# A change to a kernel

A Trainium2 kernel in raw Bass. Each change is traced through the code before it is run; then its result is given, and at the end why.

## The inputs

From the reference program:

~~~python
kernel_name = 'mk_xattn_ffn_d4_seqx_r8_e6ba6d'
~~~

The reference program's inputs, by name, type and shape:

~~~text
x: float32 [4, 256, 128]
ctx_1024: float32 [4, 512, 128]
mask_BxS2_bk0: bool [4, 512]
mask_1x1xSxS2_bk0: bool [1, 1, 256, 512]
mask_BxS2_bf1: bool [4, 512]
L0_xattn_g1: float32 [128]
L0_xattn_b1: float32 [128]
L0_xattn_g2: float32 [128]
L0_xattn_b2: float32 [128]
L0_xattn_Wq: float32 [128, 1024]
L0_xattn_Wkv: float32 [128, 2048]
L0_xattn_Wout: float32 [1024, 128]
L0_ffn_Wg: float32 [128, 8]
L0_ffn_Ws1: float32 [128, 256]
L0_ffn_Ws3: float32 [128, 256]
L0_ffn_Ws2: float32 [256, 128]
L0_ffn_We1: float32 [8, 128, 256]
L0_ffn_We3: float32 [8, 128, 256]
L0_ffn_We2: float32 [8, 256, 128]
L1_xattn_Wq: float32 [128, 128]
L1_xattn_Wk: float32 [128, 128]
L1_xattn_Wv: float32 [128, 128]
L1_xattn_Wo: float32 [128, 128]
L1_xattn_bo: float32 [128]
L1_ffn_routing_W: float32 [8, 128]
L1_ffn_expert_bias: float32 [8]
L1_ffn_sW1: float32 [128, 64]
L1_ffn_sb1: float32 [64]
L1_ffn_sW2: float32 [64, 128]
L1_ffn_sb2: float32 [128]
L1_ffn_rW1: float32 [8, 128, 64]
L1_ffn_rb1: float32 [8, 64]
L1_ffn_rW2: float32 [8, 64, 128]
L1_ffn_rb2: float32 [8, 128]
L2_xattn_Wq: float32 [128, 128]
L2_ffn_W1: float32 [8, 128, 512]
L2_ffn_b1: float32 [8, 512]
L2_ffn_W2: float32 [8, 512, 128]
L2_ffn_b2: float32 [8, 128]
L2_ffn_gate_W: float32 [128, 8]
L2_ffn_shared_W: float32 [128, 128]
L2_ffn_shared_b: float32 [128]
L2_ffn_gamma: float32 [128]
L2_ffn_beta: float32 [128]
L3_xattn_Wq: float32 [128, 128]
L3_xattn_bq: float32 [128]
L3_xattn_Wk: float32 [128, 128]
L3_xattn_bk: float32 [128]
L3_xattn_Wv: float32 [128, 128]
L3_xattn_bv: float32 [128]
L3_xattn_Wo: float32 [128, 128]
L3_xattn_bo: float32 [128]
L3_ffn_gate_w: float32 [128, 4]
L3_ffn_gate_b: float32 [4]
L3_ffn_sw1: float32 [2, 128, 512]
L3_ffn_sb1: float32 [2, 512]
L3_ffn_sw2: float32 [2, 512, 128]
L3_ffn_sb2: float32 [2, 128]
L3_ffn_rw1: float32 [4, 128, 512]
L3_ffn_rb1: float32 [4, 512]
L3_ffn_rw2: float32 [4, 512, 128]
L3_ffn_rb2: float32 [4, 128]
~~~

## The kernel

This version passes the check below. Parts that the changes do not touch are left out, as marked.

~~~python
from contextlib import ExitStack
import concourse.bass as bass
from concourse import mybir
ALU = mybir.AluOpType
ACT = mybir.ActivationFunctionType
F32 = mybir.dt.float32
F32R = mybir.dt.float32r
U8 = mybir.dt.uint8
AX_X = mybir.AxisListType.X
AX_XY = mybir.AxisListType.XY
P = 128
D = 128
EPS = 1e-5
FAR = 1e30
NEVER = 3.0e38
HEADS = 16
MOE = {
# ... lines 18 to 24 left out
def build(nc, a, out):
    B, S, _ = a["x"].shape
    S2 = a["ctx_1024"].shape[1]
    NT, CT = S // P, S2 // P
    KV0 = S2 + S
    HALF = HEADS // 2
    ATT = {
# ... lines 32 to 35 left out
    with ExitStack() as ctx:
        def sb(name, shape, dt=F32):
            return ctx.enter_context(nc.sbuf_tensor(name, shape, dt))
        wq0 = sb("wq0", [P, 1024])
        wkv0 = sb("wkv0", [P, 2048])
        wo0 = sb("wo0", [P, HALF, D])
        wqkv = {t: sb("wqkv_" + t, [P, 3, D]) for t in ("a1", "a3")}
        wo_pad = {t: sb("wo_pad_" + t, [P, 4, D]) for t in ("a1", "a3")}
        wq2 = sb("wq2", [P, D])
        w_up = {"f1": sb("up_f1", [P, 10, 64])}
        w_dn = {"f1": sb("dn_f1", [P, 10, D])}
        big = sb("big", [P, 2 * 8 * 512])
        w_up["f0"] = big[:, 0:9 * 512].rearrange("p (e j f) -> p e j f", e=9, j=2)
        w_dn["f0"] = big[:, 9 * 512:9 * 768].rearrange("p (e c o) -> p e c o", e=9, c=2)
        w_up["f2"] = w_up["f3"] = big_up = big[:, 0:4096].rearrange("p (e f) -> p e f", e=8)
        w_dn["f2"] = w_dn["f3"] = big_dn = big[:, 4096:8192].rearrange("p (e c o) -> p e c o", e=8, c=4)
        w_shared2 = sb("w_shared2", [P, D])
        w_gate = {t: sb("gate_" + t, [P, MOE[t]["routed"]]) for t in MOE}
        b_gate = {"f1": sb("bgate_f1", [P, 8]), "f3": sb("bgate_f3", [P, 4])}
        b_up = {"f1": sb("bup_f1", [P, 5]), "f2": sb("bup_f2", [P, 32]), "f3": sb("bup_f3", [P, 24])}
        b_dn = {"f1": sb("bdn_f1", [9, D]), "f2": sb("bdn_f2", [8, D]), "f3": sb("bdn_f3", [6, D])}
        gb0 = sb("gb0", [P, 4])
        split = sb("split", [P, 2])
        lane8 = sb("lane8", [P, 4])
        bqk3 = sb("bqk3", [P, 2, 4])
# ... lines 61 to 66 stand in the diff
        neg_half = sb("neg_half", [P, 6])
        pos_half = sb("pos_half", [P, 2, 8])
        bias1 = sb("bias1", [P, NT, S2])
        bias2 = sb("bias2", [P, NT, S])
        mask1_u8 = sb("mask1_u8", [P, NT, S2], U8)
        tok = sb("tok", [P, 2, CT + NT, D])
        X = tok[:, :, CT:CT + NT, :]
        nrm = sb("nrm", [P, CT + NT, D])
        stats = sb("stats", [P, CT + NT, 6])
        mv = sb("mv", [P, CT + NT, 2])
        var_eps = sb("var_eps", [P, CT + NT])
        rstd = sb("rstd", [P, CT + NT])
        ctxT = sb("ctxT", [P, 2, S2])
        kvT = sb("kvT", [P, KV0])
        xnT = sb("xnT", [P, 2, S])
        mask_u8 = sb("mask_u8", [P, 2, 2, S2], U8)
        bias0 = sb("bias0", [P, KV0])
# ... lines 84 to 91 left out
        vals = sb("vals", [P, 6, 1024])
# ... lines 93 to 111 left out
        acc = o_raw[:, 0, :].rearrange("p (k d) -> p k d", d=D)
        gl = sb("gl", [P, 2, NT, D])
# ... lines 114 to 117 left out
        ps = ctx.enter_context(nc.psum_tensor("ps", [P, 8, 512], F32))
        def sem(name):
            return ctx.enter_context(nc.semaphore(name))
        w_early, w_rest, w_out = sem("w_early"), sem("w_rest"), sem("w_out")
# ... lines 122 to 130 stand in the diff
                                                "turned", "pt_dve", "y")]
                if t != "a2":
                    names += [t + "_" + n for n in ("pt_act", "av", "o_raw", "linv", "r", "oT",
                                                    "qm_act")]
            else:
                names += [t + "_" + n for n in ("logits", "logit", "r_act", "comb", "up", "act", "down", "y_used")]
                names += ["f0_h"] if t == "f0" else [t + "_" + n for n in ("combT", "combT_sb", "b2", "r_mid")]
        names += ["f1_r_pool", "f2_sh", "f2_gl", "f2_e_stats", "f2_e_rstd"]
        s = {n: sem(n) for n in names}
        nums = sorted(x.num for x in s.values())
        assert nums == list(range(nums[0], nums[0] + len(nums)))
        block = ctx.enter_context(nc.Block())
        def unit(t, u):
            c, rest = divmod(u, NT * ATT[t]["hpc"])
            qt, j = divmod(rest, ATT[t]["hpc"])
# ... lines 146 to 154 left out
        def before(t, r, name):
            once = {"stats": NT, "rstd": 1, "normed": NT, "xT": NT, "xnT": 1, "x_done": NT}[name]
            more = {"stats": CT + NT, "rstd": 1, "normed": CT + NT, "xT": CT, "xnT": 1}.get(name, 0)
            return once * nth(t, r) + more * min(nth(t, r), 2)
# ... lines 159 to 183 left out
        def proj_out(t, j):
            if t == "a0":
# ... lines 186 to 189 left out
                return vals[:, k, 512 * half:512 * half + 512], ps[:, j % 6, :]
# ... lines 191 to 194 left out
        def expert_groups(t):
            e, n = MOE[t]["routed"], MOE[t]["shared"]
            if t == "f1":
# ... lines 198 to 200 left out
            return sum(len(x) for x in groups[:g])
        def down_before(t, u):
            return first_of(expert_groups(t), (u - 8) // MOE[t]["chunks"] + 1)
        def iteration_end(eng, me):
# ... lines 205 to 274 stand in the diff
                for r in range(2):
                    one = bass.ds(2 * i + r, 1)
                    load(tok[:, r, 0:CT, :], a["ctx_1024"][one].rearrange("o (t p) d -> p (o t) d", p=P))
                    load(X[:, r], a["x"][one].rearrange("o (t p) d -> p (o t) d", p=P))
                    load(mask_u8[:, r, 0, :], a["mask0"][one, :].broadcast_to([P, S2]))
                    load(mask_u8[:, r, 1, :], a["mask3"][one, :].broadcast_to([P, S2]))
                    load(ctxT[:, r, :], a["ctxT"][one].rearrange("o d s -> d (o s)"))
                def load_big(which, dst, src):
                    sp.dma_start(dst, src).then_inc(s[which], 16)
                load_big("big0_loaded", w_up["f0"][:, 8, 0, :], a["L0_ffn_Ws1"])
                load_big("big0_loaded", w_up["f0"][:, 8, 1, :], a["L0_ffn_Ws3"])
                load_big("big0_loaded", w_dn["f0"][:, 8], a["L0_ffn_Ws2"].rearrange("(c p) o -> p c o", p=P))
                load_big("big0_loaded", w_up["f0"][:, 0:8, 0, :], a["L0_ffn_We1"].rearrange("e d f -> d e f"))
                load_big("big0_loaded", w_up["f0"][:, 0:8, 1, :], a["L0_ffn_We3"].rearrange("e d f -> d e f"))
                for e in range(8):
                    load_big("big0_loaded", w_dn["f0"][:, e], a["L0_ffn_We2"][e].rearrange("(c p) o -> p c o", p=P))
                sp.wait_ge(s["x_done"], before("f0", 1, "x_done") + NT)
                for e in range(0, 8, 4):
                    load_big("big2_loaded", big_up[:, e:e + 4, :], a["L2_ffn_W1"][e:e + 4].rearrange("e d f -> d e f"))
                    load_big("big2_loaded", big_dn[:, e:e + 4], a["L2_ffn_W2"][e:e + 4].rearrange("e (c p) o -> p e c o", p=P))
                sp.wait_ge(s["x_done"], before("f2", 1, "x_done") + NT)
                load_big("big3_loaded", big_up[:, 0:4, :], a["L3_ffn_rw1"].rearrange("e d f -> d e f"))
                load_big("big3_loaded", big_up[:, 4:6, :], a["L3_ffn_sw1"].rearrange("e d f -> d e f"))
                load_big("big3_loaded", big_dn[:, 0:4], a["L3_ffn_rw2"].rearrange("e (c p) o -> p e c o", p=P))
                load_big("big3_loaded", big_dn[:, 4:6], a["L3_ffn_sw2"].rearrange("e (c p) o -> p e c o", p=P))
                for r in range(2):
                    sp.wait_ge(s["x_done"], before("f3", r, "x_done") + NT)
                    sp.dma_start(out[bass.ds(2 * i + r, 1)].rearrange("o (t p) d -> p (o t) d", p=P), X[:, r]) \
                        .then_inc(s["stored"], 16)
                sp.wait_ge(s["stored"], 32)
                sp.wait_ge(s["ended"], 4)
                sp.sem_clear(range(nums[0], nums[-1] + 1))
                for e in go:
# ... lines 308 to 328 stand in the diff
            for c0, n, w in ((0, 2, 64), (2, HEADS, 8)):
# ... lines 330 to 336 stand in the diff
                                        channel_multiplier=-1).then_inc(consts_ready, 1)
            with pool.Fori(0, B // 2):
                def root(mean_var, tmp, dst, signal):
                    nc.gpsimd.tensor_scalar(tmp, mean_var[:, :, 1], EPS, None, ALU.add).then_inc(s["pool_step"], 1)
                    n_pool[0] += 1
                    pool.wait_ge(s["pool_step"], n_pool[0])
                    nc.gpsimd.tensor_tensor(dst, tmp, neg_half[:, 0:tmp.shape[1]], ALU.pow).then_inc(signal, 1)
                n_pool = [0]
                def ready_next(t, r):
                    n = before(t, r, "stats")
                    if t == "a0":
                        pool.wait_ge(s["stats"], n + CT + NT)
                        root(mv[:], var_eps[:], rstd[:], s["rstd"])
                        n += CT + NT
                    pool.wait_ge(s["stats"], n + NT)
                    root(mv[:, CT:CT + NT, :], var_eps[:, CT:CT + NT], rstd[:, CT:CT + NT], s["rstd"])
                    if t == "f1":
                        pool.wait_ge(s["f1_r_mid"], since(t, r, "r_mid") + 1)
                        nc.gpsimd.tensor_tensor(rt[3][:], rt[2][:], pos_half[:], ALU.pow).then_inc(s["f1_r_pool"], 1)
                ready_next(*RUNS[0])
                for n, (t, r) in enumerate(RUNS):
                    if (t, r) == ("f0", 0):
                        pool.wait_ge(s["x_done"], before(t, r, "x_done"))
                        nc.gpsimd.memset(vals_pad, 0.0).then_inc(s["vals_zeroed"], 1)
                    if n + 1 < len(RUNS):
                        ready_next(*RUNS[n + 1])
                    if t == "f2":
                        pool.wait_ge(s["f2_e_stats"], since(t, r, "e_stats") * NT + NT)
                        root(end_mv[:], end_var[:], end_rstd[:], s["f2_e_rstd"])
                iteration_end(pool, "pool")
        @block.tensor
# ... lines 368 to 380 stand in the diff
                    for k in range(CT):
                        pe.wait_ge(s["normed"], ready + k + 1)
                        tr(ps[:, 7, P * k:P * k + P], nrm[:, k, :], ident[:]).then_inc(s["xT"], 1)
                    ready += CT + NT
                    pe.wait_ge(s["xnT"], seen + 1)
                for k in range(NT):
                    pe.wait_ge(s["normed"], ready + k + 1)
                    tr(ps[:, 7, P * k:P * k + P], nrm[:, CT + k, :], ident[:]).then_inc(s["xT"], 1)
            def route(t, r):
                if t[0] == "a":
                    return
                pe.wait_ge(s["xnT"], before(t, r, "xnT") + 1)
                for k in range(NT):
                    m = mm(ps[:, 7, 8 * k:8 * k + MOE[t]["routed"]], xnT[:, r, P * k:P * k + P], w_gate[t][:],
                           start=True, stop=True)
                if t == "f2":
                    for k in range(NT):
                        m = mm(ps[:, 7, S + P * k:S + P * k + P], xnT[:, r, P * k:P * k + P], w_shared2[:],
                               start=True, stop=True)
                m.then_inc(s[t + "_logits"], 1)
            def projections(t, r):
                for j, (n, lhsT, rhs) in enumerate(proj_jobs(t, r)):
# ... lines 403 to 406 left out
                    mm(ps[:, j % 6, 0:n], lhsT, rhs, start=True, stop=True).then_inc(s[t + "_proj"], 1)
            def stacked_projections(t, r):
                for g in range(4):
                    if g == 2:
                        pe.wait_ge(s["x_done"], before(t, r, "x_done"))
                    for w, rhs in ((1, ctxT[:, r, :]), (0, xnT[:, r, :])):
# ... lines 413 to 420 left out
            def q_projection(t, r):
                if nth(t, r):
                    pe.wait_ge(s["x_done"], before(t, r, "x_done"))
# ... lines 424 to 428 left out
            def attention(t, r, after):
# ... lines 430 to 469 left out
                def av(g):
# ... lines 471 to 473 left out
                    if g == 0:
                        if t == "a0":
                            pe.wait_ge(s[t + "_qm"], since(t, r, "qm") + HEADS // 2)
                            pe.wait_ge(s[t + "_qm_act"], since(t, r, "qm_act") + HEADS // 2)
# ... lines 478 to 503 left out
                wo = wo0 if t == "a0" else wo_pad[t]
# ... lines 505 to 510 left out
            def attention2(r, after):
                t = "a2"
                pe.wait_ge(s["x_done"], before(t, r, "x_done"))
                mm(ps[:, 0, 0:S], wq2[:], ctxT[:, r, 0:S], start=True, stop=True).then_inc(s[t + "_proj"], 1)
# ... lines 515 to 517 left out
                mm(ps[:, 6, 0:S], wq2[:], xnT[:, r, :], start=True, stop=True).then_inc(s[t + "_qproj"], 1)
# ... lines 519 to 537 left out
            def mixture(t, r, after):
                cfg = MOE[t]
                ne, nch = cfg["routed"] + cfg["shared"], cfg["chunks"]
                if t == "f2":
                    pe.wait_ge(s["big2_loaded"], N_BIG)
                if t == "f3":
                    pe.wait_ge(s["big3_loaded"], N_BIG)
                groups = expert_groups(t)
                units = [(g, c) for g in range(len(groups)) for c in range(nch)]
                def up(u):
                    g, c = units[u]
                    if u >= 4:
                        pe.wait_ge(s[t + ("_h" if t == "f0" else "_act")], since(t, r, "up") + u - 3)
# ... lines 551 to 561 left out
                def down(g):
                    pe.wait_ge(s[t + ("_h" if t == "f0" else "_act")], since(t, r, "up") + nch * (g + 1))
                    for i, e in enumerate(groups[g]):
# ... lines 565 to 567 left out
                        elif r == 1 and t == "f0":
                            pe.wait_ge(s["x_done"], before(t, r, "x_done"))
# ... lines 570 to 578 left out
                def biases():
                    pe.wait_ge(s["x_done"], before(t, r, "x_done"))
                    pe.wait_ge(s[t + "_comb"], since(t, r, "comb") + 1)
                    for k in range(NT):
                        m = tr(ps[0:ne, 6, P * k:P * k + P], comb[:, r, k, 0:ne], ident[:])
                    m.then_inc(s[t + "_combT"], 1)
                    pe.wait_ge(s[t + "_combT_sb"], since(t, r, "combT_sb") + 1)
                    for k in range(NT):
                        m = mm(ps[:, 6, P * k:P * k + P], combT[0:ne, P * k:P * k + P], b_dn[t][:], start=True, stop=True)
# ... lines 588 to 590 left out
                for g in range(len(groups)):
                    for u in range(nch * (g + 1), min(nch * (g + 2), len(units))):
                        up(u)
                    down(g)
                    if g == 1 and t != "f0":
# ... lines 596 to 601 stand in the diff
                turn_x(*RUNS[0])
                for n, (t, r) in enumerate(RUNS):
                    after = RUNS[n + 1] if n + 1 < len(RUNS) else None
                    if n and RUNS[n - 1][0][0] == "f" and t[0] == "a":
# ... lines 606 to 612 stand in the diff
                    pe.wait_ge(s["xnT"], before(t, r, "xnT") + (2 if t == "a0" else 1))
                    if t == "a2":
# ... lines 615 to 620 stand in the diff
                        stacked_projections(t, r)
                    attention(t, r, after)
                iteration_end(pe, "pe")
# ... lines 624 to 629 stand in the diff
                U = HEADS * NT
                def exps(u):
                    act.wait_ge(s[t + "_biased"], since(t, r, "biased") + u + 1)
                    p = prob[:, u % 4, 0:nk]
# ... lines 634 to 649 left out
                for i in range(U + 7):
# ... lines 651 to 660 left out
                    if after and i == (U + 4 if after[0] == "f1" else 27):
                        ready_router(*after)
            def stacked(t, g, keys):
                j = 1 if keys else 0
                dst, src = (kst if keys else qst)[:, g, :], stack_out(g, keys)
                if t == "a3":
                    ins = f(dst, src, ACT.Identity, bias=bqk3_split[:, j, g:g + 1], scale=split[:, j:j + 1])
                else:
                    ins = f(dst, src, ACT.Copy, scale=split[:, j:j + 1])
                ins.then_inc(s[t + "_ev_act"], 1)
            def stacked_queries(t, r, h):
                act.wait_ge(s[t + "_ev_dve"], since(t, r, "ev_dve") + 2 * (h // 4) + 2)
                f(qst_m[:, h, :], qst[:, h // 4, :], ACT.Copy, scale=lane8[:, h % 4:h % 4 + 1]) \
                    .then_inc(s[t + "_qm_act"], 1)
# ... lines 675 to 681 stand in the diff
                    f(kvT[:, S2:KV0], ps[:, 7, 0:S], ACT.Identity, bias=gb0[:, 3:4], scale=gb0[:, 2:3]) \
                        .then_inc(s["xnT"], 1)
                    return
                act.wait_ge(s["xT"], n + NT)
                nc.scalar.copy(xnT[:, r, :], ps[:, 7, 0:S]).then_inc(s["xnT"], 1)
            def ready_router(t, r):
                if t == "f0":
                    act.wait_ge(s[t + "_logit"], since(t, r, "logit") + 1)
                    f(rt[1][:], logit[:], ACT.Exp, scale=-1.0).then_inc(s[t + "_r_act"], 1)
                elif t == "f1":
# ... lines 692 to 700 left out
                if t == "f2":
                    act.wait_ge(s["f2_sh"], since("f2", r, "sh") + 1)
                    f(gl[:, r], gl[:, r], ACT.Gelu).then_inc(s["f2_gl"], 1)
            def mixture(t, r, after):
                groups, nch = expert_groups(t), MOE[t]["chunks"]
                for u in range(len(groups) * nch):
# ... lines 707 to 720 left out
                    col = e // 2 if t == "f1" else e * nch + c
                    f(h, ps[:, u % 4, 0:S], {"f1": ACT.Silu, "f2": ACT.Gelu, "f3": ACT.Relu}[t],
                      bias=b_up[t][:, col:col + 1]).then_inc(s[t + "_act"], 1)
                if after and t == "f1":
                    ready_router(*after)
            with act.Fori(0, B // 2):
                ready_tokens(*RUNS[0])
                for n, (t, r) in enumerate(RUNS):
# ... lines 729 to 732 left out
                    if t == "a2":
                        act.wait_ge(s[t + "_proj"], since(t, r, "proj") + 1 + NT)
                        nc.scalar.copy(vals[:, 2, 0:S], ps[:, 1, 0:S]).then_inc(s[t + "_ev_act"], 1)
                    elif t == "a0":
                        nj = len(proj_jobs(t))
                        for j in range(1, nj, 2):
                            act.wait_ge(s[t + "_proj"], since(t, r, "proj") + j + 1)
                            dst, src = proj_out(t, j)
                            nc.scalar.copy(dst, src).then_inc(s[t + "_ev_act"], 1)
# ... lines 742 to 757 left out
                    else:
# ... lines 759 to 763 left out
                        if t == "a1":
                            act.wait_ge(s["vals_zeroed"], 1)
                        act.wait_ge(s[t + "_proj"], since(t, r, "proj") + 9)
                        nc.scalar.copy(vals_pad[:, :, :, 0:8], ps[:, 4, :].rearrange("p (k h i) -> p k h i", k=CT, i=8)) \
                            .then_inc(s[t + "_ev_act"], 1)
                        attention(t, r, after)
                iteration_end(act, "act")
# ... lines 771 to 792 stand in the diff
                ins.then_inc(s["dve_step"], 1)
                dve.wait_ge(s["dve_step"], step[0])
            def spread(src, lo, hi):
                for k in range(lo, hi):
                    ins = v.bn_stats(stats[:, k, :], src[:, k, :])
                link(ins)
                for k in range(lo, hi):
                    v.bn_aggr(mv[:, k, :], stats[:, k, :]).then_inc(s["stats"], 1)
            def normed(src, lo, hi, n_rstd):
                dve.wait_ge(s["rstd"], n_rstd)
                for k in range(lo, hi):
                    v.tensor_scalar(nrm[:, k, :], src[:, k, :], mv[:, k, 0:1], rstd[:, k:k + 1], ALU.subtract, ALU.mult) \
                        .then_inc(s["normed"], 1)
            def ready_spread(t, r):
                if nth(t, r) >= 2:
                    dve.wait_ge(s["x_done"], NT * (nth(t, r) - 1))
                dve.wait_ge(s["xT"], before(t, r, "xT"))
# ... lines 810 to 813 left out
            def ready_normed(t, r):
                n, m = before(t, r, "rstd"), before(t, r, "normed")
                if t != "a0":
                    normed(tok[:, r], CT, CT + NT, n + 1)
                    return
                normed(tok[:, r], 0, CT + NT, n + 1)
                dve.wait_ge(s["normed"], m + CT + NT)
                spread(nrm, CT, CT + NT)
                normed(nrm, CT, CT + NT, n + 2)
# ... lines 823 to 828 stand in the diff
                v.tensor_scalar(kvT[:, 0:S2], ps[:, 7, 0:S2], gb0[:, 0:1], gb0[:, 1:2], ALU.mult, ALU.add) \
                    .then_inc(s["xnT"], 1)
            def attention(t, r, after):
                nk, hpc, rows, scale = (ATT[t][x] for x in ("nk", "hpc", "rows", "scale"))
                half = nk // P // 2
                U = HEADS * NT
                def add_bias(u):
# ... lines 836 to 840 left out
                    bias = {"a0": bias0[:], "a1": bias1[:, unit(t, u)[1], :], "a3": bias3[:]}[t]
                    v.tensor_tensor_reduce(out=prob[:, u % 4, 0:nk], in0=sc, in1=bias, scale=-scale, scalar=NEVER,
                                           op0=ALU.add, op1=ALU.min, accum_out=negmax[:, u:u + 1]) \
# ... lines 844 to 852 left out
                def inverse(c):
# ... lines 854 to 858 left out
                    for qt in range(NT):
                        ins = v.tensor_copy(linv_wide[:, c % 2, qt, :].rearrange("p (h r) -> p h r", h=hpc),
                                            linv[:, hs, qt:qt + 1].broadcast_to([P, hpc, rows]))
                    ins.then_inc(s[t + "_linv"], 1)
                def scale_out(c):
                    dve.wait_ge(s[t + "_r"], since(t, r, "r") + c + 1)
                    dve.wait_ge(s[t + "_o_raw"], since(t, r, "o_raw") + c + 1)
                    v.tensor_tensor(oT[:, c, :], o_raw[:, c % 2, :], ps[:, 6, S:2 * S], ALU.mult).then_inc(s[t + "_oT"], 1)
                w = NT * hpc
                for i in range(U + 8):
                    if i >= 4 and (i - 4) % w == w - 1 and (i - 4) // w < HEADS // hpc:
                        inverse((i - 4) // w)
                    if i >= 7 and (i - 7) % w == w - 1 and (i - 7) // w < HEADS // hpc:
# ... lines 872 to 883 left out
                        ready_logits(*after)
                    if after and i == 30 and after[0] != "f1":
                        ready_weights(*after)
                    if 3 <= i < U + 3:
# ... lines 888 to 894 stand in the diff
                        .then_inc(s["x_done"], 1)
                if after and after[0] == "f1":
                    ready_weights(*after)
            def stacked(t, r, g, keys):
                j = 1 if keys else 0
                dst, src = (kst if keys else qst)[:, g, :], stack_out(g, keys)
                dve.wait_ge(s[t + "_ev_act"], since(t, r, "ev_act") + 2 * g + 2 - j)
                if t == "a3":
                    ins = v.scalar_tensor_tensor(out=dst, in0=src, scalar=bqk3[:, j, g:g + 1], in1=dst, op0=ALU.add,
                                                 op1=ALU.add)
                else:
                    ins = v.tensor_tensor(dst, src, dst, ALU.add)
                ins.then_inc(s[t + "_ev_dve"], 1)
            def stacked_queries(t, r, h):
                dve.wait_ge(s[t + "_ev_dve"], since(t, r, "ev_dve") + 2 * (h // 4) + 2)
                v.tensor_scalar(qst_m[:, h, :], qst[:, h // 4, :], lane8[:, h % 4:h % 4 + 1], None, ALU.mult) \
                    .then_inc(s[t + "_qm"], 1)
            def attention2(r, after):
# ... lines 913 to 932 left out
                for qt in range(NT):
                    dve.wait_ge(s[t + "_y"], since(t, r, "y") + NT)
                    v.scalar_tensor_tensor(out=X[:, r, qt, :], in0=ps[:, 6, P * qt:P * qt + P], scalar=linv[:, 0, qt:qt + 1],
                                           in1=X[:, r, qt, :], op0=ALU.mult, op1=ALU.add).then_inc(s["x_done"], 1)
                ready_weights(*after)
            def ready_logits(t, r):
                if t[0] == "a":
                    return
                E = MOE[t]["routed"]
# ... lines 942 to 947 left out
                if t in b_gate:
                    for k in range(NT):
                        ins = v.tensor_tensor(logit[:, k, 0:E], b_gate[t][:], lg[:, k, :], ALU.add)
                else:
                    ins = v.tensor_copy(logit[:, :, 0:E], lg)
                ins.then_inc(s[t + "_logit"], 1)
                if t == "f2":
                    for k in range(NT):
                        ins = v.tensor_tensor(gl[:, r, k, :], sb2[:, 0, :], ps[:, 7, S + P * k:S + P * k + P], ALU.add)
                    ins.then_inc(s["f2_sh"], 1)
                dve.wait_ge(s[t + "_logit"], since(t, r, "logit") + 1)
                for k in range(NT):
                    ins = v.max(top8[:, k, :], logit[:, k, :])
                link(ins)
                if t in ("f2", "f3"):
                    for k in range(NT):
                        ins = v.tensor_scalar(rt[1][:, k, :], logit[:, k, :], top8[:, k, 0:1], None, ALU.subtract)
                    ins.then_inc(s[t + "_r_mid"], 1)
                link(v.memset(top8[:, :, 2:8], NEVER))
                for k in range(NT):
                    ins = v.match_replace(cut[:, k, :], top8[:, k, :], logit[:, k, :], -NEVER)
                link(ins)
                link(v.tensor_tensor(rt[0][:], cut[:], logit[:], ALU.not_equal))
            def ready_weights(t, r):
                if t[0] == "a":
                    return
                E = MOE[t]["routed"]
                if t == "f0":
                    dve.wait_ge(s[t + "_r_act"], since(t, r, "r_act") + 1)
                    link(v.tensor_scalar(rt[2][:], rt[1][:], 1.0, None, ALU.add))
                    link(v.reciprocal(rt[3][:], rt[2][:]))
                elif t == "f1":
                    dve.wait_ge(s[t + "_r_act"], since(t, r, "r_act") + 3)
                    v.scalar_tensor_tensor(out=rt[2][:], in0=logit[:], scalar=0.0, in1=rt[1][:], op0=ALU.max,
                                           op1=ALU.add).then_inc(s[t + "_r_mid"], 1)
                    dve.wait_ge(s["f1_r_pool"], since("f1", r, "r_pool") + 1)
                else:
                    dve.wait_ge(s[t + "_r_act"], since(t, r, "r_act") + 1)
                if t == "f1":
                    v.tensor_tensor(comb[:, r, :, 0:E], rt[3][:, :, 0:E], rt[0][:, :, 0:E], ALU.mult).then_inc(s[t + "_comb"], 1)
                else:
                    link(v.tensor_tensor(rt[4][:], rt[3][:], rt[0][:], ALU.mult))
                    link(v.tensor_reduce(rsum[:], (rt[3] if t == "f3" else rt[4])[:], AX_X, ALU.add))
                    link(v.reciprocal(rinv[:], rsum[:]))
                    for k in range(NT):
                        ins = v.tensor_scalar(comb[:, r, k, 0:E], rt[4][:, k, 0:E], rinv[:, k:k + 1],
# ... lines 994 to 999 stand in the diff
                total = acc if t == "f2" else X[:, r]
                if t == "f2":
                    dve.wait_ge(s["f2_gl"], since("f2", r, "gl") + 1)
                    link(v.tensor_scalar(acc, gl[:, r], 0.5, None, ALU.mult))
                def hidden(u):
# ... lines 1005 to 1007 left out
                    v.tensor_tensor(hT[:, u % 8 // 2, u % 2, :], act_tmp[:, u % 4, :], ps[:, u % 4, S:2 * S], ALU.mult) \
                        .then_inc(s[t + "_h"], 1)
                def add_expert(n, e):
                    dve.wait_ge(s[t + "_down"], since(t, r, "down") + n + 1)
                    for k in range(NT):
                        if n >= 1:
                            dve.wait_ge(s[t + "_y_used"], since(t, r, "y_used") + NT * (n - 1) + k + 1)
                        last = t == "f0" and n == ne - 1
                        v.scalar_tensor_tensor(out=total[:, k, :], in0=ps[:, 4 + n % 2, P * k:P * k + P],
                                               scalar=comb[:, r, k, e:e + 1], in1=total[:, k, :], op0=ALU.mult,
                                               op1=ALU.add).then_inc(s["x_done" if last else t + "_y_used"], 1)
# ... lines 1019 to 1021 left out
                if t == "f0":
                    for u in range(nch):
                        hidden(u)
                for g in range(len(groups)):
                    if t == "f0":
                        for u in range(nch * (g + 1), min(nch * (g + 2), nch * len(groups))):
                            hidden(u)
                    for i, e in enumerate(groups[g]):
                        add_expert(first_of(groups, g) + i, e)
                    if g == 0 and after:
                        ready_spread(*after)
                    if g == 1 and after:
# ... lines 1034 to 1039 stand in the diff
                        ready_weights(*after)
                if t == "f0":
                    return
                dve.wait_ge(s[t + "_b2"], since(t, r, "b2") + 1)
                dve.wait_ge(s[t + "_y_used"], since(t, r, "y_used") + NT * ne)
                for k in range(NT):
                    ins = v.tensor_tensor(total[:, k, :], total[:, k, :], ps[:, 6, P * k:P * k + P], ALU.add)
                    if t == "f2":
                        link(ins)
                    else:
                        ins.then_inc(s["x_done"], 1)
                if t == "f2":
                    for k in range(NT):
                        ins = v.bn_stats(end_stats[:, k, :], acc[:, k, :])
                    link(ins)
                    for k in range(NT):
                        v.bn_aggr(end_mv[:, k, :], end_stats[:, k, :]).then_inc(s["f2_e_stats"], 1)
                    dve.wait_ge(s["f2_e_rstd"], since("f2", r, "e_rstd") + 1)
                    for k in range(NT):
                        ins = v.tensor_scalar(acc[:, k, :], acc[:, k, :], end_mv[:, k, 0:1], end_rstd[:, k:k + 1],
                                              ALU.subtract, ALU.mult)
                    for j, op in ((1, ALU.mult), (2, ALU.add)):
                        link(ins)
                        for k in range(NT):
                            ins = v.tensor_tensor(acc[:, k, :], acc[:, k, :], sb2[:, j, :], op)
                    link(ins)
                    for k in range(NT):
                        v.tensor_tensor(X[:, r, k, :], X[:, r, k, :], acc[:, k, :], ALU.add).then_inc(s["x_done"], 1)
            with dve.Fori(0, B // 2):
                step[0] = 0
                dve.wait_ge(s["loaded"], N_LOAD)
                ready_spread(*RUNS[0])
                ready_normed(*RUNS[0])
                ready_context(*RUNS[0])
                for n, (t, r) in enumerate(RUNS):
# ... lines 1075 to 1081 stand in the diff
                    if t == "a2":
                        attention2(r, after)
                        continue
                    if t != "a1":
                        v.tensor_scalar(bias0[:, 0:S2], mask_u8[:, r, 0 if t == "a0" else 1, :], -1.0, FAR, ALU.add, ALU.mult)
                    for j in range(0, len(proj_jobs(t)), 2):
                        dve.wait_ge(s[t + "_proj"], since(t, r, "proj") + j + 1)
                        dst, src = proj_out(t, j)
                        v.tensor_copy(dst, src).then_inc(s[t + "_ev_dve"], 1)
                    if t == "a0":
                        for c in range(0, HALF, 2):
                            dve.wait_ge(s[t + "_qproj"], since(t, r, "qproj") + c + 1)
                            for j in range(2):
                                v.tensor_scalar(qm[:, 2 * c + j, :], ps[:, 6, 0:S], rowmask[:, j:j + 1], None, ALU.mult) \
# ... lines 1096 to 1132 left out
~~~

## The check

Each version is built for the chip and then run in the instruction-level simulator with its race detector on. The run must end, and the outputs must be finite and agree with the reference within bounds. A version can fail by a data race, a semaphore race, a deadlock, NaN or inf, wrong values, a read of memory that it has not written, or a refusal by the build. The simulator fills memory that was never written with NaN and refuses most reads of bytes that still belong to an earlier tile. The race detector takes semaphore waits and drains, with what follows from them, as order. Queue order serves between TensorE's matmuls and transposes, except in the row-tile case below; on another engine it does not order a compute instruction's write after an earlier compute instruction's read, whatever the distance. It also counts as data races, when nothing orders them, two engines on one PSUM bank and 32-partition quadrant, reads included; two matmuls from different row tiles of one tiling mode into one bank and quadrant; and two Pool instructions in which different Q7 cores both read or both write the same 16 partitions, the cores being counted from each operand's start partition. A wait on an engine's compute instruction covers its earlier compute instructions. Most reads of SBUF or PSUM bytes last written under another tensor's name are refused, padding included.

## Change 1, to the kernel above

~~~diff
--- before.py
+++ after.py
@@ -61,6 +61,7 @@
         bqk3_split = sb("bqk3_split", [P, 2, 4])
         bv_pad = sb("bv_pad", [P, 4])
         bo = {"a1": sb("bo_a1", [P, D]), "a3": sb("bo_a3", [P, D])}
+        bo3_all = sb("bo3_all", [P, D])
         sb2 = sb("sb2", [P, 3, D])
         ident = sb("ident", [P, P])
         rowmask = sb("rowmask", [P, 2 + HEADS])
@@ -122,9 +123,8 @@
         masks = sem("masks")
         zeroed = sem("zeroed")
         consts_ready = sem("consts_ready")
-        setup_dve, setup_pe = sem("setup_dve"), sem("setup_pe")
         go = {e: sem("go_" + e) for e in ("pe", "act", "dve", "pool")}
-        names = ["stats", "rstd", "normed", "xT", "xnT", "x_done", "loaded", "vals_zeroed", "big0_loaded", "big2_loaded", "big3_loaded", "dve_step", "pool_step", "stored", "ended"]
+        names = ["bv_wide", "bv_out", "bo3", "stats", "rstd", "normed", "xT", "xnT", "x_done", "loaded", "vals_zeroed", "big0_loaded", "big2_loaded", "big3_loaded", "dve_step", "pool_step", "stored", "ended"]
         for t in PHASES:
             if t[0] == "a":
                 names += [t + "_" + n for n in ("proj", "ev_dve", "ev_act", "qproj", "qm", "scores", "biased", "exped",
@@ -205,70 +205,11 @@
             eng.drain().then_inc(s["ended"], 1)
             eng.wait_ge(go[me], 1)
             eng.sem_clear(go[me])
-        n_early, n_rest = [0], [0]
+        N_EARLY, N_REST = 16 * 7, 16 * 55
         N_LOAD, N_BIG0, N_BIG = 16 * 10, 16 * 13, 16 * 4
         N_CONSTS = 1 + NT + 2
         @block.sync
         def _(sp):
-            def early(dst, src):
-                sp.dma_start(dst, src).then_inc(w_early, 16)
-                n_early[0] += 16
-            def rest(dst, src):
-                sp.dma_start(dst, src).then_inc(w_rest, 16)
-                n_rest[0] += 16
-            def col(name):
-                return a[name].rearrange("(p o) -> p o", o=1)
-            for j, n in enumerate(("g1", "b1", "g2", "b2")):
-                early(gb0[:, j:j + 1], col("L0_xattn_" + n))
-            early(wkv0[:], a["L0_xattn_Wkv"])
-            early(wq0[:], a["L0_xattn_Wq"])
-            early(wo0[:], a["L0_xattn_Wout"].rearrange("(c p) o -> p c o", p=P))
-            early(mask1_u8[:], a["mask1"].rearrange("(t p) k -> p t k", p=P))
-            for t, l in (("a1", "L1"), ("a3", "L3")):
-                early(bo[t][:], a[f"{l}_xattn_bo"].rearrange("(o d) -> o d", o=1).broadcast_to([P, D]))
-            sp.wait_ge(zeroed, 5)
-            for t, l in (("a1", "L1"), ("a3", "L3")):
-                wo = a[f"{l}_xattn_WoT"].rearrange("(c j i) o -> j i c o", c=4, j=4)
-                for j in range(4):
-                    early(wo_pad[t][32 * j:32 * j + 8], wo[j])
-            bv = a["L3_xattn_bv"].rearrange("(c j i) -> j i c", c=4, j=4)
-            with nc.allow_non_contiguous_dma(reason="128 biases into columns"):
-                for j in range(4):
-                    early(bv_pad[32 * j:32 * j + 8, :], bv[j])
-            rest(w_gate["f0"][:], a["L0_ffn_Wg"])
-            for t, l in (("a1", "L1"), ("a3", "L3")):
-                for j, n in enumerate("qkv"):
-                    rest(wqkv[t][:, j, :], a[f"{l}_xattn_W{n}T"])
-            with nc.allow_non_contiguous_dma(reason="128 biases into columns"):
-                for j, n in enumerate(("bq", "bk")):
-                    for k in range(4):
-                        early(bqk3[32 * k:32 * k + 32, j, :], a["L3_xattn_" + n].rearrange("(g r) -> r g", r=32))
-            rest(w_gate["f1"][:], a["L1_ffn_routing_WT"])
-            rest(b_gate["f1"][:], a["L1_ffn_expert_bias"].rearrange("(o d) -> o d", o=1).broadcast_to([P, 8]))
-            rest(w_up["f1"][:, 0:8, :], a["L1_ffn_rW1"].rearrange("e d f -> d e f"))
-            rest(w_up["f1"][:, 8, :], a["L1_ffn_sW1"])
-            rest(b_dn["f1"][0:8, :], a["L1_ffn_rb2"])
-            rest(b_dn["f1"][8:9, :], a["L1_ffn_sb2"].rearrange("(o d) -> o d", o=1))
-            rest(wq2[:], a["L2_xattn_WqT"])
-            rest(w_gate["f2"][:], a["L2_ffn_gate_W"])
-            rest(w_shared2[:], a["L2_ffn_shared_W"])
-            rest(b_up["f2"][:], a["L2_ffn_b1c"])
-            rest(b_dn["f2"][:], a["L2_ffn_b2"])
-            for j, n in enumerate(("shared_b", "gamma", "beta")):
-                rest(sb2[:, j, :], a["L2_ffn_" + n].rearrange("(o d) -> o d", o=1).broadcast_to([P, D]))
-            rest(w_gate["f3"][:], a["L3_ffn_gate_w"])
-            rest(b_gate["f3"][:], a["L3_ffn_gate_b"].rearrange("(o d) -> o d", o=1).broadcast_to([P, 4]))
-            rest(b_up["f3"][:, 0:16], a["L3_ffn_rb1c"])
-            rest(b_up["f3"][:, 16:24], a["L3_ffn_sb1c"])
-            rest(b_dn["f3"][0:4, :], a["L3_ffn_rb2"])
-            rest(b_dn["f3"][4:6, :], a["L3_ffn_sb2"])
-            rest(b_up["f1"][:, 0:4], a["L1_ffn_rb1c"])
-            rest(b_up["f1"][0:64, 4:5], col("L1_ffn_sb1"))
-            w2 = a["L1_ffn_rW2"].rearrange("(q two) h o -> two h q o", two=2)
-            pad_dn = w_dn["f1"][:].rearrange("p (q two) o -> p two q o", two=2)
-            rest(pad_dn[0:64, 0, 0:4, :], w2[0])
-            rest(pad_dn[64:128, 1, 0:4, :], w2[1])
-            rest(w_dn["f1"][0:64, 8, :], a["L1_ffn_sW2"])
             with sp.Fori(0, B // 2) as i:
                 def load(dst, src):
                     sp.dma_start(dst, src).then_inc(s["loaded"], 16)
@@ -308,21 +249,16 @@
                     sp.sem_inc(go[e], 1)
         @block.gpsimd
         def _(pool):
-            nc.gpsimd.memset(wo_pad["a1"][:], 0.0).then_inc(zeroed, 1)
-            nc.gpsimd.memset(wo_pad["a3"][:], 0.0).then_inc(zeroed, 1)
-            nc.gpsimd.memset(bv_pad[:], 0.0).then_inc(zeroed, 1)
-            nc.gpsimd.memset(b_up["f1"][:], 0.0).then_inc(zeroed, 1)
-            nc.gpsimd.memset(w_dn["f1"][:], 0.0).then_inc(zeroed, 1)
-            nc.gpsimd.memset(w_up["f1"][:, 9, :], 0.0).then_inc(zeroed, 1)
-            nc.gpsimd.memset(bias0[:], 0.0).then_inc(zeroed, 1)
-            nc.gpsimd.memset(neg_half[:], -0.5).then_inc(zeroed, 1)
-            nc.gpsimd.memset(pos_half[:], 0.5).then_inc(zeroed, 1)
-            nc.gpsimd.memset(ident[:], 0.0).then_inc(zeroed, 1)
-            nc.gpsimd.memset(rowmask[:], 1.0).then_inc(zeroed, 1)
-            nc.gpsimd.memset(bias2[:], 0.0).then_inc(zeroed, 1)
-            pool.wait_ge(zeroed, 12)
+            for tile, value in ((ident, 0.0), (neg_half, -0.5), (rowmask, 1.0)):
+                nc.gpsimd.memset(tile[:], value).then_inc(masks, 1)
+            pool.wait_ge(masks, 3)
             nc.gpsimd.affine_select(out=ident[:], in_=ident[:], compare_op=ALU.not_equal, fill=1.0, base=0,
                                     pattern=[[-1, P]], channel_multiplier=1).then_inc(consts_ready, 1)
+            for tile in (wo_pad["a1"][:], wo_pad["a3"][:], bv_pad[:], b_up["f1"][:], w_dn["f1"][:], w_up["f1"][:, 9, :],
+                         bias0[:], bias2[:]):
+                nc.gpsimd.memset(tile, 0.0).then_inc(zeroed, 1)
+            nc.gpsimd.memset(pos_half[:], 0.5).then_inc(zeroed, 1)
+            pool.wait_ge(zeroed, 9)
             for t in range(NT):
                 nc.gpsimd.affine_select(out=bias2[:, t, :], in_=bias2[:, t, :], compare_op=ALU.is_ge, fill=-FAR,
                                         base=P * t, pattern=[[-1, S]], channel_multiplier=1).then_inc(consts_ready, 1)
@@ -330,7 +266,7 @@
                 m = rowmask[:, c0:c0 + n]
                 nc.gpsimd.affine_select(out=m, in_=m, compare_op=ALU.is_ge, fill=0.0, base=0, pattern=[[-w, n]],
                                         channel_multiplier=1).then_inc(masks, 1)
-            pool.wait_ge(masks, 2)
+            pool.wait_ge(masks, 5)
             for c0, n, w in ((0, 2, 64), (2, HEADS, 8)):
                 m = rowmask[:, c0:c0 + n]
                 nc.gpsimd.affine_select(out=m, in_=m, compare_op=ALU.is_ge, fill=0.0, base=w - 1, pattern=[[w, n]],
@@ -368,13 +304,12 @@
         def _(pe):
             mm, tr = nc.tensor.matmul, nc.tensor.transpose
             pe.wait_ge(consts_ready, N_CONSTS)
-            pe.wait_ge(w_early, n_early[0])
-            pe.wait_ge(setup_dve, 1)
-            for c in range(4):
-                m = mm(ps[:, 0, 0:D], vals[:, c, 0:P], wo_pad["a3"][:, c, :],
-                       start=(c == 0), stop=(c == 3))
-            m.then_inc(setup_pe, 1)
-            pe.wait_ge(setup_dve, 2)
+            def constant_out():
+                pe.wait_ge(s["bv_wide"], 1)
+                pe.wait_ge(s["x_done"], before("f0", 0, "x_done"))
+                for c in range(4):
+                    m = mm(ps[:, 6, 0:D], vals[:, 2 + c, 0:P], wo_pad["a3"][:, c, :], start=(c == 0), stop=(c == 3))
+                m.then_inc(s["bv_out"], 1)
             def turn_x(t, r):
                 ready, seen = before(t, r, "normed"), before(t, r, "xnT")
                 if t == "a0":
@@ -596,6 +531,8 @@
                         biases()
                     if after and g == 2:
                         turn_x(*after)
+                    if (t, r) == ("f0", 0) and g == 5:
+                        constant_out()
                     if after and g == 3:
                         route(*after)
             with pe.Fori(0, B // 2):
@@ -606,7 +543,7 @@
                         pe.wait_ge(s["x_done"], before(t, r, "x_done"))
                     if t == "f0":
                         pe.wait_ge(s["big0_loaded"], N_BIG0)
-                        pe.wait_ge(w_rest, n_rest[0])
+                        pe.wait_ge(w_rest, N_REST)
                     if t[0] == "f":
                         mixture(t, r, after)
                         continue
@@ -615,6 +552,7 @@
                         attention2(r, after)
                         continue
                     if t == "a0":
+                        pe.wait_ge(w_early, N_EARLY)
                         projections(t, r)
                         q_projection(t, r)
                     else:
@@ -624,6 +562,67 @@
         @block.scalar
         def _(act):
             f = nc.scalar.activation
+            issued = {"early": 0, "rest": 0}
+            def early(dst, src):
+                act.dma_start(dst, src).then_inc(w_early, 16)
+                issued["early"] += 1
+            def rest(dst, src):
+                act.dma_start(dst, src).then_inc(w_rest, 16)
+                issued["rest"] += 1
+            def col(name):
+                return a[name].rearrange("(p o) -> p o", o=1)
+            for j, n in enumerate(("g1", "b1", "g2", "b2")):
+                early(gb0[:, j:j + 1], col("L0_xattn_" + n))
+            early(wkv0[:], a["L0_xattn_Wkv"])
+            early(wq0[:], a["L0_xattn_Wq"])
+            early(wo0[:], a["L0_xattn_Wout"].rearrange("(c p) o -> p c o", p=P))
+            rest(mask1_u8[:], a["mask1"].rearrange("(t p) k -> p t k", p=P))
+            for t, l in (("a1", "L1"), ("a3", "L3")):
+                rest(bo[t][:], a[f"{l}_xattn_bo"].rearrange("(o d) -> o d", o=1).broadcast_to([P, D]))
+            act.wait_ge(zeroed, 5)
+            for t, l in (("a1", "L1"), ("a3", "L3")):
+                wo = a[f"{l}_xattn_WoT"].rearrange("(c j i) o -> j i c o", c=4, j=4)
+                for j in range(4):
+                    rest(wo_pad[t][32 * j:32 * j + 8], wo[j])
+            bv = a["L3_xattn_bv"].rearrange("(c j i) -> j i c", c=4, j=4)
+            with nc.allow_non_contiguous_dma(reason="128 biases into columns"):
+                for j in range(4):
+                    rest(bv_pad[32 * j:32 * j + 8, :], bv[j])
+            rest(w_gate["f0"][:], a["L0_ffn_Wg"])
+            for t, l in (("a1", "L1"), ("a3", "L3")):
+                for j, n in enumerate("qkv"):
+                    rest(wqkv[t][:, j, :], a[f"{l}_xattn_W{n}T"])
+            with nc.allow_non_contiguous_dma(reason="128 biases into columns"):
+                for j, n in enumerate(("bq", "bk")):
+                    for k in range(4):
+                        rest(bqk3[32 * k:32 * k + 32, j, :], a["L3_xattn_" + n].rearrange("(g r) -> r g", r=32))
+            rest(w_gate["f1"][:], a["L1_ffn_routing_WT"])
+            rest(b_gate["f1"][:], a["L1_ffn_expert_bias"].rearrange("(o d) -> o d", o=1).broadcast_to([P, 8]))
+            rest(w_up["f1"][:, 0:8, :], a["L1_ffn_rW1"].rearrange("e d f -> d e f"))
+            rest(w_up["f1"][:, 8, :], a["L1_ffn_sW1"])
+            rest(b_dn["f1"][0:8, :], a["L1_ffn_rb2"])
+            rest(b_dn["f1"][8:9, :], a["L1_ffn_sb2"].rearrange("(o d) -> o d", o=1))
+            rest(wq2[:], a["L2_xattn_WqT"])
+            rest(w_gate["f2"][:], a["L2_ffn_gate_W"])
+            rest(w_shared2[:], a["L2_ffn_shared_W"])
+            rest(b_up["f2"][:], a["L2_ffn_b1c"])
+            rest(b_dn["f2"][:], a["L2_ffn_b2"])
+            for j, n in enumerate(("shared_b", "gamma", "beta")):
+                rest(sb2[:, j, :], a["L2_ffn_" + n].rearrange("(o d) -> o d", o=1).broadcast_to([P, D]))
+            rest(w_gate["f3"][:], a["L3_ffn_gate_w"])
+            rest(b_gate["f3"][:], a["L3_ffn_gate_b"].rearrange("(o d) -> o d", o=1).broadcast_to([P, 4]))
+            rest(b_up["f3"][:, 0:16], a["L3_ffn_rb1c"])
+            rest(b_up["f3"][:, 16:24], a["L3_ffn_sb1c"])
+            rest(b_dn["f3"][0:4, :], a["L3_ffn_rb2"])
+            rest(b_dn["f3"][4:6, :], a["L3_ffn_sb2"])
+            rest(b_up["f1"][:, 0:4], a["L1_ffn_rb1c"])
+            rest(b_up["f1"][0:64, 4:5], col("L1_ffn_sb1"))
+            w2 = a["L1_ffn_rW2"].rearrange("(q two) h o -> two h q o", two=2)
+            pad_dn = w_dn["f1"][:].rearrange("p (q two) o -> p two q o", two=2)
+            rest(pad_dn[0:64, 0, 0:4, :], w2[0])
+            rest(pad_dn[64:128, 1, 0:4, :], w2[1])
+            rest(w_dn["f1"][0:64, 8, :], a["L1_ffn_sW2"])
+            assert (16 * issued["early"], 16 * issued["rest"]) == (N_EARLY, N_REST)
             def attention(t, r, after):
                 nk, hpc = ATT[t]["nk"], ATT[t]["hpc"]
                 half = nk // P // 2
@@ -675,7 +674,7 @@
             def ready_tokens(t, r):
                 n = before(t, r, "xT")
                 if t == "a0":
-                    act.wait_ge(w_early, n_early[0])
+                    act.wait_ge(w_early, N_EARLY)
                     act.wait_ge(s["xT"], n + CT + NT)
                     if r == 1:
                         act.wait_ge(s["a0_qproj"], HALF)
@@ -771,22 +770,6 @@
         @block.vector
         def _(dve):
             v = nc.vector
-            dve.wait_ge(consts_ready, N_CONSTS)
-            dve.wait_ge(w_early, n_early[0])
-            v.tensor_scalar(bias1[:], mask1_u8[:], -1.0, FAR, ALU.add, ALU.mult)
-            v.tensor_copy(vals[:, 0:4, 0:P], bv_pad[:].rearrange("p (c o) -> p c o", o=1).broadcast_to([P, 4, P])) \
-                .then_inc(setup_dve, 1)
-            dve.wait_ge(setup_pe, 1)
-            v.tensor_tensor(bo["a3"][:], bo["a3"][:], ps[:, 0, 0:D], ALU.add).then_inc(setup_dve, 1)
-            v.tensor_reduce(lane8[:], rowmask[:, 2:2 + HEADS].rearrange("p (q j) -> p j q", j=4), AX_X, ALU.add)
-            v.tensor_scalar(split[:, 0:1], rowmask[:, 1:2], -1.0, None, ALU.mult)
-            v.tensor_reduce(split[:, 1:2], rowmask[:, 2:2 + HEADS].rearrange("p (a b j) -> p b a j", a=2, b=2)[:, 1],
-                            AX_XY, ALU.add, negate=True).then_inc(setup_dve, 1)
-            dve.wait_ge(setup_dve, 3)
-            for j in range(2):
-                ins = v.tensor_scalar(bqk3_split[:, j, :], bqk3[:, j, :], split[:, j:j + 1], None, ALU.mult)
-            ins.then_inc(setup_dve, 1)
-            dve.wait_ge(setup_dve, 4)
             step = [0]
             def link(ins):
                 step[0] += 1
@@ -823,6 +806,7 @@
             def ready_context(t, r):
                 if t != "a0":
                     return
+                dve.wait_ge(w_early, N_EARLY)
                 dve.wait_ge(s["xT"], before(t, r, "xT") + CT)
                 if r == 1:
                     dve.wait_ge(s["a0_qproj"], HALF)
@@ -888,7 +872,7 @@
                         copy_turned(i - 3)
                 if t != "a0":
                     for k in range(NT):
-                        link(v.tensor_tensor(X[:, r, k, :], X[:, r, k, :], bo[t][:], ALU.add))
+                        link(v.tensor_tensor(X[:, r, k, :], X[:, r, k, :], (bo3_all if t == "a3" else bo[t])[:], ALU.add))
                 dve.wait_ge(s[t + "_y"], since(t, r, "y") + NT)
                 for k in range(NT):
                     v.tensor_tensor(X[:, r, k, :], X[:, r, k, :], ps[:, 6, P * k:P * k + P], ALU.add) \
@@ -994,6 +978,19 @@
                                               1.0 / 3.0 if t == "f0" else 1.0, ALU.mult, ALU.mult)
                     ins.then_inc(s[t + "_comb"], 1)
                 dve.wait_ge(s[t + "_comb"], since(t, r, "comb") + 1)
+            def later_constants():
+                dve.wait_ge(consts_ready, N_CONSTS)
+                v.tensor_copy(vals[:, 2:6, 0:P], bv_pad[:].rearrange("p (c o) -> p c o", o=1).broadcast_to([P, 4, P])) \
+                    .then_inc(s["bv_wide"], 1)
+                v.tensor_scalar(bias1[:], mask1_u8[:], -1.0, FAR, ALU.add, ALU.mult)
+                v.tensor_reduce(lane8[:], rowmask[:, 2:2 + HEADS].rearrange("p (q j) -> p j q", j=4), AX_X, ALU.add)
+                v.tensor_scalar(split[:, 0:1], rowmask[:, 1:2], -1.0, None, ALU.mult)
+                link(v.tensor_reduce(split[:, 1:2], rowmask[:, 2:2 + HEADS].rearrange("p (a b j) -> p b a j", a=2, b=2)[:, 1],
+                                     AX_XY, ALU.add, negate=True))
+                for j in range(2):
+                    v.tensor_scalar(bqk3_split[:, j, :], bqk3[:, j, :], split[:, j:j + 1], None, ALU.mult)
+                dve.wait_ge(s["bv_out"], 1)
+                v.tensor_tensor(bo3_all[:], bo["a3"][:], ps[:, 6, 0:D], ALU.add).then_inc(s["bo3"], 1)
             def mixture(t, r, after):
                 groups, nch = expert_groups(t), MOE[t]["chunks"]
                 ne = first_of(groups, len(groups))
@@ -1034,6 +1031,8 @@
                         ready_normed(*after)
                     if g == 1 and t != "f0":
                         turned_weights()
+                    if (t, r) == ("f0", 0) and g == 5:
+                        later_constants()
                     if g == 3 and after:
                         ready_logits(*after)
                     if g == 4 and after:
@@ -1075,7 +1074,7 @@
                     after = RUNS[n + 1] if n + 1 < len(RUNS) else None
                     dve.wait_ge(s["x_done"], before(t, r, "x_done"))
                     if t == "f0":
-                        dve.wait_ge(w_rest, n_rest[0])
+                        dve.wait_ge(w_rest, N_REST)
                     if t[0] == "f":
                         mixture(t, r, after)
                         continue
~~~

### Trace

1. Hunks in order.
- Tile `bo3_all` [P, D], 512 bytes per partition.
- `setup_dve` and `setup_pe` go; `bv_wide`, `bv_out` and `bo3` join `names`.
- The counters become `N_EARLY` = 112 and `N_REST` = 880, and SP loses all weight loads.
- Pool order changes: `masks` counts 3 memsets and 2 selects, `zeroed` counts 9.
- PE: setup matmuls become `constant_out` (bank 6, `vals[:, 2:6]`), called in ("f0", 0) at `g == 5`. PE now waits for `w_early` only at a0.
- ACT issues the weight DMAs. mask1, bo, wo_pad, bv_pad and bqk3 move from early to rest.
- DVE: the setup block becomes `later_constants`, `ready_context` waits for `w_early`, and a3 adds `bo3_all`.

2. Counts. Early: 4 gb0 columns, wkv0, wq0, wo0, so 7 × 16 = 112. Rest, running: mask1 1, bo 3, wo_pad 11, bv_pad 15, gate f0 16, wqkv 22, bqk3 30, gate and bias f1 32, up f1 34, b_dn f1 36, wq2 37, gate f2 38, shared 39, b_up and b_dn f2 41, sb2 44, gate and bias f3 46, b_up f3 48, b_dn f3 50, b_up f1 52, pad_dn 54, the last 55. That is 880, so the assert holds and each wait for a total asks for every increment.

3. Pool setup. Can a DMA precede its memset? `act.wait_ge(zeroed, 5)` stands before wo_pad, bv_pad, `b_up["f1"]` and `w_dn["f1"]`, which are exactly the first five memsets of the loop. ident and rowmask are selected after `masks` reaches 3, the second rowmask pass after 5, and bias2 after `zeroed` reaches 9. `consts_ready` reaches 1 + NT + 2 only after all of these. Closed by those waits.

4. Removed DVE wait for `consts_ready`. DVE writes `bias0[:, 0:S2]` in a0, after Pool's memset. `ready_normed` first waits for `rstd`, which Pool raises after its whole setup; that covers the memset. rowmask in a0 is used after `a0_qproj`, and PE waited for `consts_ready`. gb0 is guarded by `N_EARLY` on ACT and on DVE. PE reads wkv0, wq0 and wo0 after the a0 wait. These hold.

5. `later_constants` and `constant_out`, deadlock. Groups of f0 are not printed; with one expert per group there are nine, and g = 5 exists. At g = 5 PE issues up units 12 and 13 and down 5, then waits for `bv_wide`. DVE runs `hidden(12)`, `hidden(13)`, `add_expert(5)`, then the copy that raises `bv_wide`, then waits for `bv_out`. PE needs nothing from DVE that lies after that wait. No cycle.

6. Memory of that pair. `vals_pad` is a left-out view; Pool zeroes it at ("f0", 0). With CT = 4, 16 heads and a 32-wide slot it would be 2048 elements, rows 0 and 1, apart from rows 2 to 5, but the defining line is not printed. Attention's reads of vals ended before `x_done` of a0, on which DVE waited. Bank 6 was last read by the DVE add that raises `x_done`, and `constant_out` waits for it; f0 uses banks 0 to 5 and 7. The four matmuls have one start and one stop, so the group is clean. The next writer of bank 6 is a later attention, after f0's `x_done`, which DVE raises after its read.

7. Consumers of the late constants. `split`, `lane8` and `bias1` are written at f0 and read in a1. The `link` waits order DVE's own reads; ACT reads `split` after PE's projection, which hangs on `normed` from DVE, later in DVE's program than `later_constants`. `bo3_all` is written before a3, under the name that is read. mask1, bqk3, bv_pad and `bo["a3"]` follow DVE's `N_REST` wait at f0, and PE's wo_pad read follows PE's.

8. Weights that PE reads before its own `w_rest` wait. That wait is under `if t == "f0":` in the run loop, just before `mixture`. Is a rest weight touched earlier? `route` reads `w_gate[t][:]`, and for ("f0", 0) it cannot sit in f0's own mixture, since there `route(*after)` serves the next run. `before` gives a0 the extra counts for two passes, so the first runs are ("a0", 0), ("a0", 1), then ("f0", 0).

9. Where does the f0 route run? ACT's attention calls `ready_router(*after)` at i = 27 when `after` is f0, and that waits for `f0_logit`. DVE's attention calls `ready_logits(*after)`. Both need `f0_logits`, so PE must issue `route("f0", 0)` inside `attention("a0", 1, ...)`, before the loop reaches the `w_rest` wait. The exact calling line is left out.

10. What then orders the DMA `rest(w_gate["f0"][:], a["L0_ffn_Wg"])` before that matmul? `route` waits only for `xnT`. ACT raises `xnT` after a `w_early` wait and `xT`; PE has waited for `w_early` at 112. Both totals count only gb0, wkv0, wq0 and wo0. A left-out wait using `n_rest[0]` would have had to change, because the name is gone, and the diff shows only the two waits at f0. `loaded` belongs to SP's DMAs, not ACT's.

11. What held it before? On SP the gate load was issued ahead of the eight bqk3 loads, then counted early, and PE waited for all of `w_early`. A later DMA of the same queue was thus awaited before the read. Now all of `w_early` is issued ahead of the gate load, so even that cover is gone. The Trainium skill's DMA page says completion is not FIFO per issuing engine and that the completion semaphore is the ordering available. ACT's later `xnT` increment proves only that the DMA was issued.

12. Other early readers: wqkv is read from a1 on, and f1's gate during or after a1; all follow PE's wait. Only the f0 gate is exposed. In time the load probably lands long before a0's second pass, so its values would be right and the missing order is what is left.

13. Weighing. Counts, setup order, bank 6 and the new handshake hold. `w_gate["f0"]`, written by an ACT-issued DMA counted on `w_rest` and read by PE in the a0 attention before any `w_rest` wait, has no order on the printed lines. The forecast is a data race, with the doubt lying in the left-out attention lines and in how DMA issue order is counted.

Verdict before the run: it fails with a data race (chance of passing: 36 in 100).

### Result

The version failed with a data race.

~~~text
RaceCondition: Single-core race (core 0)
READ(gate_f0) without proper synchronization with prior op WRITE(gate_f0) that updates w_rest to 256, but this READ only waited on w_rest >= 0. The prior op is SDMA packets on HWDGE queue of Activation (qActDynamicHW) engines 0,1,2,3,4,5,6,7,8,9,10,11,12,13,14,15 (#22 on engine 0).
Prior Instruction I-4995 : ACT DMACopy out=[dt.float32@gate_f0_set:[[8, 128], [1, 8]]] in=[dt.float32@in_L0_ffn_Wg_dram_set:[[8, 128], [1, 8]]] queue=qActDynamicHW mode=Copy oob_is_err=True cce_op=AluOpType.bypass single_packet=False ant_dge_precooked=True  update:S[w_rest]+=16
Current Instruction I-1583 :  PE Matmult wait:S[xnT]>=5 out=[dt.float32@ps_set+3584:[[4096, 128], [1, 8]]] in=[dt.float32@gate_f0_set:[[8, 128], [1, 8]], dt.float32@xnT_set:[[512, 128], [1, 128]]] start_tensor_calc=True stop_tensor_calc=True tile_size=(128, 128) tile_position=(0, 0) 
~~~

## Trying a fix

Steps 9 and 10 found it: the read of `gate_f0` waits for `xnT` >= 5, while the write raises `w_rest` to 256. Counting this one load on `w_early`, which PE awaits at a0, orders it.

~~~diff
--- before.py
+++ after.py
@@ -206,5 +206,5 @@
             eng.wait_ge(go[me], 1)
             eng.sem_clear(go[me])
-        N_EARLY, N_REST = 16 * 7, 16 * 55
+        N_EARLY, N_REST = 16 * 8, 16 * 54
         N_LOAD, N_BIG0, N_BIG = 16 * 10, 16 * 13, 16 * 4
         N_CONSTS = 1 + NT + 2
@@ -577,4 +577,5 @@
             early(wq0[:], a["L0_xattn_Wq"])
             early(wo0[:], a["L0_xattn_Wout"].rearrange("(c p) o -> p c o", p=P))
+            early(w_gate["f0"][:], a["L0_ffn_Wg"])
             rest(mask1_u8[:], a["mask1"].rearrange("(t p) k -> p t k", p=P))
             for t, l in (("a1", "L1"), ("a3", "L3")):
@@ -589,5 +590,4 @@
                 for j in range(4):
                     rest(bv_pad[32 * j:32 * j + 8, :], bv[j])
-            rest(w_gate["f0"][:], a["L0_ffn_Wg"])
             for t, l in (("a1", "L1"), ("a3", "L3")):
                 for j, n in enumerate("qkv"):
~~~

PE's a0 wait now asks for 128, which includes the gate load, and the f0 route follows that wait in PE's order. The totals become 8 and 54 loads, so the assert holds, and no memset touches the gate tile. The other rest weights are read after the `w_rest` waits at f0. What remains open is a second fault around `vals_pad` or in left-out attention lines; that seems unlikely. Chance of passing: 87 in 100.

The patched version passed the check.

The run confirms that the gate load, now counted in the 128 that PE awaits at a0, is ordered before the route's matmul; the patched version was not run on a chip. It cures the fault. The price is that ACT's and DVE's `N_EARLY` waits, too, now include a load that neither engine reads. The loads that the change moved to rest stay there, and the printed lines show no further place to mend.

## Why change 1 failed

A wait orders a read after a DMA if its count includes that DMA, or includes increments of later DMAs of the same queue that themselves land after the DMA's writes on every engine it used. PE's wait for 112 did neither: it counted only seven loads issued ahead of the gate load. Before the change the eight bqk3 loads, then early, followed the gate load on SP's queue. Likely they used the same 16 engines, and an increment lands only after every earlier write from its engine. A chip could be harmed in the first loop pass if the load is late; not run.

The trace in hindsight. The forecast before the run was right; steps 9 and 10 decided it, and step 2's running count places the gate load sixteenth among the rest loads.

Step 1 is false in "SP loses all weight loads": SP keeps its `load_big` loads of the f0, f2 and f3 expert weights.

Step 9 inferred an unprinted call; the message's wait on `xnT` shows the matmul to be the f0 route's, reached before PE had waited for `w_rest`. Step 6 guessed the layout of `vals_pad`, and step 5 assumed f0's groups and two chunks. The patched version keeps both places and step 12's other readers, so the simulator finds no fault there; it does not show that the guesses themselves are right. Step 12's remark that the load probably lands in time is a guess, not run.

To carry over. When weight loads move between queues or from one semaphore total to another, list each tile's first reader, prefetched reads such as `route` for the next run included, and check that the reader is still ordered after that load, most simply by a wait on the total that now counts it.
